# A change to a kernel

A Trainium2 kernel in raw Bass. Each change is traced through the code before it is run; then its result is given, and at the end why.

## The inputs

From the reference program:

~~~python
kernel_name = 'mk_adaln_d1_jaxref_r8_941446'
_drawn_inputs = setup_inputs
def setup_inputs(seed: int=0):
    np.random.seed(seed)
    _w = jnp.asarray
    def _L0_attn_setup():
        import jax, jax.numpy as jnp
        import numpy as np
        B, S, D, DV = (1, 512, 128, 128)
        key = jax.random.key(seed)
        kq, kk, kv, ks, kp = jax.random.split(key, 5)
        return {'q': jax.random.normal(kq, (B, S, D), dtype=jnp.float32), 'k': jax.random.normal(kk, (B, S, D), dtype=jnp.float32), 'v': jax.random.normal(kv, (B, S, DV), dtype=jnp.float32), 'scale_factor': jax.random.normal(ks, (1,), dtype=jnp.float32), 'dropout_p': jax.random.uniform(kp, (1,), dtype=jnp.float32)}
    _L0_attn_in = _L0_attn_setup()
    def _L0_ffn_setup():
        import jax, jax.numpy as jnp
        import numpy as np
        from jax import lax
        D = 128
        H = 512
        E = 8
        TOPK = 2
        key = jax.random.key(seed)
        ks = jax.random.split(key, 7)
        s = 0.02
        return {'x': jax.random.normal(ks[0], (2, 256, D), dtype=jnp.float32), 'W1': jax.random.normal(ks[1], (E, D, H), dtype=jnp.float32) * s, 'b1': jnp.zeros((E, H), dtype=jnp.float32), 'W2': jax.random.normal(ks[2], (E, H, D), dtype=jnp.float32) * s, 'b2': jnp.zeros((E, D), dtype=jnp.float32), 'Wr': jax.random.normal(ks[3], (D, E), dtype=jnp.float32) * s, 'br': jnp.zeros((E,), dtype=jnp.float32)}
    _L0_ffn_in = _L0_ffn_setup()
    _L0_c = _w((lambda *s: np.random.randn(*s).astype(np.float32) * 0.05)(4, 128))
    _L0_wmod = _w((lambda *s: np.random.randn(*s).astype(np.float32) * 0.05)(128, 6 * 128) * 128 ** (-0.5))
    _d = {'L0_attn_q': _L0_attn_in['q'], 'L0_attn_k': _L0_attn_in['k'], 'L0_attn_v': _L0_attn_in['v'], 'L0_attn_scale_factor': _L0_attn_in['scale_factor'], 'L0_attn_dropout_p': _L0_attn_in['dropout_p'], 'L0_ffn_W1': _L0_ffn_in['W1'], 'L0_ffn_b1': _L0_ffn_in['b1'], 'L0_ffn_W2': _L0_ffn_in['W2'], 'L0_ffn_b2': _L0_ffn_in['b2'], 'L0_ffn_Wr': _L0_ffn_in['Wr'], 'L0_ffn_br': _L0_ffn_in['br'], 'L0_c': _L0_c, 'L0_wmod': _L0_wmod}
    _x0 = _d['L0_attn_q']
    _d['L0_attn_q'] = jax.random.normal(jax.random.fold_in(jax.random.key(seed), 1), (4, 1024, 128), dtype=_x0.dtype)
    del _x0
    return _d
def setup_inputs(seed=0):
    import zlib
    import numpy as np
    out = dict(_drawn_inputs(seed))
    spreads = {'L0_ffn_b1': (0.0, 0.8), 'L0_ffn_b2': (0.0, 0.5), 'L0_ffn_br': (0.0, 0.47)}
    factors = {'L0_ffn_W1': 6.13, 'L0_ffn_W2': 5.546, 'L0_ffn_Wr': 3.745}
    for name, (base, spread) in spreads.items():
        noise = np.random.default_rng([zlib.crc32(name.encode()), seed]).standard_normal(out[name].shape)
        drawn = base * np.exp(spread * noise) if base else spread * noise
        out[name] = jnp.asarray(drawn.astype(out[name].dtype))
    for name, factor in factors.items():
        out[name] = (out[name] * factor).astype(out[name].dtype)
    return out
~~~

## The kernel

This version passes the check below.

~~~python
from contextlib import ExitStack
import concourse.bass as bass
from concourse import mybir
ALU = mybir.AluOpType
ACT = mybir.ActivationFunctionType
F32 = mybir.dt.float32
F32R = mybir.dt.float32r
AX_X = mybir.AxisListType.X
P = 128
TG = 4
GT = TG * P
SPLIT = 2
def adaln_block(nc, q, k, v, W1, b1, W2, b2, Wr, br, c, wmod, out):
    B, S, D = q.shape
    T = k.shape[1]
    E, _, H = W1.shape
    MODS = wmod.shape[1] // D
    KC = T // P
    HC = H // P
    NT = B * S // P
    NG = NT // TG
    GB = NG // B
    STEP = S // 4
    EPS = 1e-5
    R = E * HC + E + B
    HB = HC // 2
    EW = 2
    NW = 2 * (E // EW)
    GS = 4
    SA, CA, GA, SB, CB, GBM = range(6)
    assert D == P and T == GT and GB == 2 and MODS == 6 and KC == 4 and H == GT and E == 8
    with ExitStack() as ctx:
        def sb(name, shape, dt=F32):
            return ctx.enter_context(nc.sbuf_tensor(name, shape, dt))
        def sem(name):
            return ctx.enter_context(nc.semaphore(name))
        x_sb = sb("x_sb", [P, NT, D])
        w1hi = sb("w1hi", [P, E, H], F32R)
        w1lo = sb("w1lo", [P, E, H], F32R)
        w2hi = sb("w2hi", [P, E, HC * D], F32R)
        w2lo = sb("w2lo", [P, E, HC * D], F32R)
        h2hi = sb("h2hi", [P, 2 * GT], F32R)
        h2lo = sb("h2lo", [P, 2 * GT], F32R)
        wraw = sb("wraw", [P, 2, EW, H])
        gel = sb("gel", [P, 2, HC, GT])
        sphi = sb("sphi", [P, 2, HC, GT], F32R)
        splo = sb("splo", [P, 2, HC, GT], F32R)
        wm_sb = gel[:, 0, 0:2, :].rearrange("p a b -> p (a b)")[:, 0:MODS * D]
        ks = gel[:, 1, :, :].rearrange("p b (n d) -> p b n d", d=D)
        kT = sb("kT", [P, B * T])
        k_sb = sb("k_sb", [P, KC, D])
        v_sb = sb("v_sb", [P, KC * D])
        vg = sb("vg", [P, B * KC * D])
        pt = sb("pt", [P, KC, GT])
        probs = sb("probs", [P, 2, T])
        xh = sb("xh", [P, 2, TG, D])
        ht = sb("ht", [P, GT])
        h2 = sb("h2", [P, GT])
        acc = sb("acc", [P, GT])
        msk = sb("msk", [P, 2, GT])
        outT = sb("outT", [P, GT])
        gbc = sb("gbc", [P, GS, GT])
        gT = sb("gT", [E, GT])
        ident = sb("ident", [P, P])
        rows = outT[0:R, 0:P]
        ga_raw, ga_abs, ga_sign = acc, msk[:, 0, :], msk[:, 1, :]
        cols = sb("cols", [P, R])
        sil = sb("sil", [P, 3, B])
        mod = sb("mod", [P, MODS, B])
        gsgn = sb("gsgn", [P, 2, B])
        mod_g = sb("mod_g", [P, MODS, NG])
        xk = sb("xk", [B * KC, D])
        xkh = sb("xkh", [B * KC, D])
        kst = sb("kst", [B * KC, 6])
        kmv = sb("kmv", [B * KC, 4])
        kfac = sb("kfac", [P, B, KC])
        wr_sb = sb("wr_sb", [P, E])
        br_sb = sb("br_sb", [P, E])
        st = sb("st", [P, 2, TG, 6])
        mv = sb("mv", [P, 2, TG, 2])
        veps = sb("veps", [P, 2, TG])
        rstd = sb("rstd", [P, 2, TG])
        mhalf = sb("mhalf", [P, TG])
        warm = sb("warm", [P, 2])
        nmax = sb("nmax", [P, TG])
        rsum = sb("rsum", [P, TG])
        rinv = sb("rinv", [P, TG])
        lg = sb("lg", [P, TG, E])
        top = sb("top", [P, TG, 8])
        dlt = sb("dlt", [P, TG, E])
        keep = sb("keep", [P, TG, E])
        ex = sb("ex", [P, TG, E])
        em = sb("em", [P, TG, E])
        esum = sb("esum", [P, TG])
        einv = sb("einv", [P, TG])
        wgt = sb("wgt", [P, TG, E])
        b1c = cols[:, 0:E * HC]
        b2c = cols[:, E * HC:E * HC + E]
        cc = cols[:, E * HC + E:R]
        ps = [ctx.enter_context(nc.psum_tensor(f"ps{i}", [P, GT], F32)) for i in range(8)]
        ps_u, ps_o, ps_s, ps_x = ps[0:4], ps[4], ps[5:7], ps[7]
        ps_k, ps_rows, ps_kfac, ps_mod, ps_ga = ps[0:4], ps[4], ps[5], ps[6], ps[4]
        def first(g):
            return isinstance(g, int) and g == 0
        def scores_bank(n, t):
            return (ps_s[0], ps_s[1], ps_o, ps_u[0])[t] if isinstance(n, int) and n < 2 else ps_s[t % 2]
        def sums_bank(n):
            return ps_u[1] if first(n) else ps_x
        ONE = 1
        rows_in, xk_in, wm_in, k_in, v_in, router_in = map(sem, (
            "rows_in", "xk_in", "wm_in", "k_in", "v_in", "router_in"))
        x_in = [sem(f"x_in{i}") for i in range(B)]
        w_in = [sem(f"w_in{i}") for i in range(NW)]
        names = """zeroed ident_ready rows_T cols_ready cexp c1 crec sil_ready mod_ps mod_copied
            mod_ready mod_step modg_ready k_stat k_aggr k_var k_rstd xkh_ready kfac_ps kfac_ready ks_ready
            ks_ps kT_ready ga_ps ga_copied ga_step vg_ready w_hi w1_split w2_split""".split()
        names += """stat1 aggr1 var1 rstd1 xhat1 ht_ps ht_ready scores_ready nmax_ready exp_done pt_ps pt_ready
            pv_done x2_done rinv_ready stat2 aggr2 var2 rstd2 xhat2 h2_ps h2_ready h2_split
            log_ps lg_ready top_ready dlt_ready keep_ready ex_ready em_ready esum_ready einv_ready
            wgt_ready gT_ps gT_ready""".split()
        s = {n: sem(n) for n in names}
        names = "u_ready gel_ready sp_hi sp_ready o_ready gated added outT_done fin_ps y_done out_done".split()
        m = {n: sem("moe_" + n) for n in names}
        gbc_in = [sem(f"gbc_in{i}") for i in range(GS)]
        x_dram = q.rearrange("b s d -> (b s) d").rearrange("(n p) d -> p n d", p=P)
        xk_dram = q.rearrange("b (j r) d -> (b j) r d", r=STEP)[:, 0, :]
        out_dram = out.rearrange("b s d -> (b s) d").rearrange("(n p) d -> p n d", p=P)
        k_dram = k[0].rearrange("(n p) d -> p n d", p=P)
        v_dram = v[0].rearrange("(n p) d -> p n d", p=P)
        w1_dram = W1.rearrange("e d h -> d e h")
        w2_dram = W2.rearrange("e (c p) d -> p e c d", p=P)
        def piece(w1, w2, i):
            return (w1, w2)[i % 2][:, EW * (i // 2):EW * (i // 2 + 1), :]
        raw = [wraw[:, 0, :, :], wraw[:, 1, :, :], gbc[:, 0:EW, :], gbc[:, EW:GS, :], msk[:, :, :],
               wraw[:, 0, :, :], wraw[:, 1, :, :], wraw[:, 0, :, :]]
        RAW_WAIT = {4: (s["ga_step"], 4),
                    5: (s["w1_split"], 1), 6: (s["w2_split"], 1), 7: (s["w2_split"], 3)}
        def wait_all(eng, loaded, value, *counted):
            counted = [(of, n if isinstance(n, int) else eng.to_reg(n)) for of, n in counted]
            eng.wait_ge(loaded, value)
            for of, n in counted:
                eng.wait_ge(of, n)
        def slot_cols(t, g):
            if isinstance(g, int):
                return t[:, (g % 2) * GT:(g % 2 + 1) * GT]
            return t[:, bass.ts(g % 2, GT)]
        def batch_cols(t, g, width):
            b = g // GB if isinstance(g, int) else g >> (GB - 1)
            return t[:, b * width:(b + 1) * width] if isinstance(g, int) else t[:, bass.ts(b, width)]
        def group_tiles(g):
            return slice(g * TG, (g + 1) * TG) if isinstance(g, int) else bass.ts(g, TG)
        def col_of(mo, g):
            return mod_g[:, mo, g:g + 1] if isinstance(g, int) else mod_g[:, mo, bass.ds(g, 1)]
        def rounds(eng, do):
            do(0, before=False, att=True, inp=True, soft=False)
            with eng.Fori(1, NG - 2) as g:
                do(g, before=True, att=True, inp=True)
            do(NG - 2, before=True, att=True, inp=False)
            do(NG - 1, before=True, att=False, inp=False)
        with nc.Block() as block:
            @block.sync
            def _(sp):
                sp.dma_start(rows[0:E * HC, :], b1.rearrange("e (c p) -> (e c) p", p=P)).then_inc(rows_in, 16)
                sp.dma_start(rows[E * HC:E * HC + E, :], b2).then_inc(rows_in, 16)
                sp.dma_start(rows[E * HC + E:R, :], c).then_inc(rows_in, 16)
                def load_x(i):
                    t = slice(NT // B * i, NT // B * (i + 1))
                    sp.dma_start(x_sb[:, t, :], x_dram[:, t, :]).then_inc(x_in[i], 16)
                def load_w(i):
                    if i in RAW_WAIT:
                        sp.wait_ge(*RAW_WAIT[i])
                    e0 = EW * (i // 2)
                    dst = raw[i]
                    if i % 2 == 0:
                        sp.dma_start(dst, w1_dram[:, e0:e0 + EW, :]).then_inc(w_in[i], 16)
                    else:
                        for j in range(EW):
                            sp.dma_start(dst[:, j, :].rearrange("p (c d) -> p c d", c=HC),
                                         w2_dram[:, e0 + j, :, :]).then_inc(w_in[i], 16)
                load_x(0)
                for i in range(4):
                    load_w(i)
                load_x(1)
                for i in range(4, NW - 1):
                    load_w(i)
                for i in range(2, B):
                    load_x(i)
                def broadcast(g, e):
                    if e == 0:
                        sp.wait_ge(s["gT_ready"], g + 1)
                    if first(g) and e < GS:
                        sp.wait_ge(s["w1_split" if e < EW else "w2_split"], 2)
                    else:
                        sp.wait_ge(m["gated"], E * g + e - GS + 1)
                    sp.dma_start(gbc[:, e % GS, :], gT[e:e + 1, :].unsqueeze(1).to_broadcast([1, P, GT])).then_inc(gbc_in[e % GS], 16)
                def store(g):
                    sp.wait_ge(m["y_done"], g + 1)
                    sp.dma_start(out_dram[:, group_tiles(g), :], x_sb[:, group_tiles(g), :]).then_inc(m["out_done"], 16)
                def round_(g, before, att, inp, soft=True):
                    soft = soft and att
                    for e in range(E):
                        broadcast(g, e)
                        if first(g) and e == GS - 1:
                            load_w(NW - 1)
                    if before:
                        store(g - 1)
                rounds(sp, round_)
                store(NG - 1)
                sp.wait_ge(m["out_done"], 16 * NG)
            @block.gpsimd
            def _(pool):
                pool.memset(mhalf[:, :], -0.5).then_inc(s["zeroed"], 1)
                pool.memset(ident[:, :], 0.0).then_inc(s["zeroed"], 1)
                pool.wait_ge(s["zeroed"], 2)
                pool.affine_select(out=ident[:, :], in_=ident[:, :], compare_op=ALU.not_equal, fill=1.0,
                                   base=0, pattern=[[-1, P]], channel_multiplier=1).then_inc(s["ident_ready"], 1)
                pool.wait_ge(s["k_var"], 1)
                pool.tensor_tensor(kmv[:, 3:4], kmv[:, 2:3], mhalf[0:B * KC, 0:1], ALU.pow).then_inc(s["k_rstd"], 1)
                def root(which, n):
                    pool.wait_ge(s[f"var{which}"], n + 1)
                    pool.tensor_tensor(rstd[:, which - 1, :], veps[:, which - 1, :], mhalf[:, :],
                                       ALU.pow).then_inc(s[f"rstd{which}"], 1)
                def split_w1(i):
                    pool.wait_ge(s["w_hi"], 2 * i + 1)
                    pool.tensor_tensor(piece(w1lo, w2lo, 2 * i), raw[2 * i], piece(w1hi, w2hi, 2 * i).bitcast(F32),
                                       ALU.subtract).then_inc(s["w1_split"], 1)
                def split_input(n):
                    pool.wait_ge(s["h2_ready"], n + 1)
                    pool.tensor_tensor(slot_cols(h2lo, n), h2[:, :], slot_cols(h2hi, n).bitcast(F32),
                                       ALU.subtract).then_inc(s["h2_split"], 1)
                def add(g, e):
                    pool.wait_ge(m["gated"], E * g + e + 1)
                    if e > 1:
                        pool.wait_ge(m["added"], (E - 1) * g + e - 1)
                    pool.tensor_tensor(acc[:, :], acc[:, :], msk[:, e % 2, :], ALU.add).then_inc(m["added"], 1)
                def scale_out(g):
                    wait_all(pool, s["modg_ready"], 1, (m["added"], (E - 1) * (g + 1)), (m["fin_ps"], ONE + g))
                    pool.tensor_tensor(outT[:, :], acc[:, :], col_of(GBM, g).to_broadcast([P, GT]), ALU.mult).then_inc(m["outT_done"], 1)
                root(1, 0)
                pool.wait_ge(v_in, 16)
                pool.wait_ge(s["ga_step"], 4)
                for b in range(B):
                    pool.tensor_tensor(vg[:, b * KC * D:(b + 1) * KC * D].rearrange("p (n d) -> p n d", d=D),
                                       v_sb[:, :].rearrange("p (n d) -> p n d", d=D),
                                       ga_raw[:, b * D:(b + 1) * D].unsqueeze(1).to_broadcast([P, KC, D]),
                                       ALU.mult).then_inc(s["vg_ready"], 1)
                root(1, 1)
                split_w1(0)
                root(2, 0)
                split_input(0)
                for i in range(1, NW // 2):
                    split_w1(i)
                def round_(g, before, att, inp, soft=True):
                    soft = soft and att
                    for e in range(E):
                        if e == 2 and inp:
                            root(1, g + 2)
                        if e == 3 and att:
                            root(2, g + 1)
                        if e == 5 and att:
                            split_input(g + 1)
                        if e > 0:
                            add(g, e)
                    scale_out(g)
                rounds(pool, round_)
            @block.tensor
            def _(pe):
                pe.sem_inc(m["fin_ps"], ONE)
                pe.wait_ge(s["ident_ready"], 1)
                pe.wait_ge(rows_in, 48)
                pe.transpose(ps_rows[:, 0:R], rows, ident[0:R, 0:R]).then_inc(s["rows_T"], 1)
                pe.wait_ge(s["xkh_ready"], 1)
                pe.transpose(ps_kfac[:, 0:B * KC], xkh[:, :], ident[0:B * KC, 0:B * KC]).then_inc(s["kfac_ps"], 1)
                pe.wait_ge(s["sil_ready"], 1)
                pe.wait_ge(wm_in, 16)
                for mo in range(MODS):
                    mm = pe.matmul(ps_mod[:, mo * B:(mo + 1) * B], wm_sb[:, mo * D:(mo + 1) * D], sil[:, 2, :],
                                   start=True, stop=True)
                mm.then_inc(s["mod_ps"], 1)
                for b in range(B):
                    mm = pe.matmul(ps_ga[:, b * D:(b + 1) * D], sil[:, 2, b:b + 1].to_broadcast([P, P]),
                                   wm_sb[:, GA * D:(GA + 1) * D], start=True, stop=True)
                mm.then_inc(s["ga_ps"], 1)
                def turn(to, of):
                    for t in range(TG):
                        mm = pe.transpose(to[:, t * P:(t + 1) * P], of[:, t, :], ident[:, :])
                    return mm
                def turn_keys(b):
                    pe.wait_ge(s["ks_ready"], b + 1)
                    turn(ps_k[b], ks[:, b, :, :]).then_inc(s["ks_ps"], 1)
                def turn_input(n):
                    pe.wait_ge(s["xhat1"], n + 1)
                    if isinstance(n, int) and n == 1:
                        pe.wait_ge(s["pt_ready"], TG)
                    elif not first(n):
                        pe.wait_ge(s["lg_ready"], n)
                    turn(ps_x, xh[:, 0, :, :]).then_inc(s["ht_ps"], 1)
                def scores(n, t):
                    if t == 0:
                        pe.wait_ge(s["ht_ready"], n + 1)
                    if t >= 2 and not (isinstance(n, int) and n < 2):
                        pe.wait_ge(s["exp_done"], TG * n + t - 1)
                    pe.matmul(scores_bank(n, t)[:, :], ht[:, t * P:(t + 1) * P], batch_cols(kT, n, T),
                              start=True, stop=True).then_inc(s["scores_ready"], 1)
                def turn_probs(n, t):
                    pe.wait_ge(s["exp_done"], TG * n + t + 1)
                    if isinstance(n, int) and n == 1 and t < 3:
                        pe.wait_ge(*((s["ht_ready"], 2), (s["h2_ready"], 1), (s["lg_ready"], 1))[t])
                    elif t > 0:
                        pe.wait_ge(s["pt_ready"], TG * n + t)
                    elif not first(n):
                        pe.wait_ge(s["gT_ready"], n)
                    turn(ps_x, probs[:, t % 2, :].rearrange("p (c n) -> p c n", c=KC)).then_inc(s["pt_ps"], 1)
                def sums(n, tiles=range(TG)):
                    pe.wait_ge(s["pt_ready"], TG * n + tiles[-1] + 1)
                    if isinstance(n, int) and n == 1:
                        pe.wait_ge(s["gT_ready"], 1)
                    for t in tiles:
                        for j in range(KC):
                            mm = pe.matmul(sums_bank(n)[:, t * P:(t + 1) * P], pt[:, j, t * P:(t + 1) * P],
                                           batch_cols(vg, n, KC * D)[:, j * D:(j + 1) * D], start=(j == 0), stop=(j == KC - 1))
                    if tiles[-1] == TG - 1:
                        mm.then_inc(s["pv_done"], 1)
                def turn_input2(n, result):
                    pe.wait_ge(s["xhat2"], n + 1)
                    if first(n):
                        pe.wait_ge(s["pt_ready"], TG + 1)
                    if result:
                        pe.wait_ge(m["y_done"], n - 1)
                    turn(ps_x, xh[:, 1, :, :]).then_inc(s["h2_ps"], 1)
                def logits(n):
                    pe.wait_ge(s["h2_ready"], n + 1)
                    if first(n):
                        pe.wait_ge(s["pt_ready"], TG + 2)
                    for t in range(TG):
                        mm = pe.matmul(ps_x[:, t * E:(t + 1) * E], h2[:, t * P:(t + 1) * P], wr_sb[:, :],
                                       start=True, stop=True)
                    mm.then_inc(s["log_ps"], 1)
                def turn_gates(n, inp):
                    pe.wait_ge(s["wgt_ready"], n + 1)
                    if first(n):
                        pe.wait_ge(s["pt_ready"], 2 * TG)
                    else:
                        pe.wait_ge(*(s["ht_ready"], n + 2) if inp else (s["lg_ready"], n + 1))
                    for t in range(TG):
                        mm = pe.transpose(ps_x[0:E, t * P:(t + 1) * P], wgt[:, t, :], ident[:, :])
                    mm.then_inc(s["gT_ps"], 1)
                def turn_out(g, free, count):
                    pe.wait_ge(m["outT_done"], g + 1)
                    pe.wait_ge(free, count)
                    for t in range(TG):
                        mm = pe.transpose(ps_x[:, t * P:(t + 1) * P], outT[:, t * P:(t + 1) * P], ident[:, :])
                    mm.then_inc(m["fin_ps"], 1)
                def up(g, e):
                    if first(g) and e % EW == 0:
                        pe.wait_ge(s["w1_split"], e // EW + 1)
                    if e == 0:
                        pe.wait_ge(s["h2_split"], g + 1)
                    for j in range(HC):
                        if not (first(g) and e == 0):
                            pe.wait_ge(m["gel_ready"], HC * (E * g + e - 1) + j + 1)
                        w = slice(j * P, (j + 1) * P)
                        pe.matmul(ps_u[j][:, :], w1lo[:, e, w], slot_cols(h2hi, g), start=True, stop=False)
                        pe.matmul(ps_u[j][:, :], w1hi[:, e, w], slot_cols(h2lo, g), start=False, stop=False)
                        pe.matmul(ps_u[j][:, :], w1hi[:, e, w], slot_cols(h2hi, g), start=False, stop=True).then_inc(m["u_ready"], 1)
                def down(g, e):
                    i = E * g + e
                    if first(g) and e % EW == 0:
                        pe.wait_ge(s["w2_split"], e // EW + 1)
                    if not (first(g) and e == 0):
                        pe.wait_ge(m["gated"], i)
                    for j in range(HC):
                        if j % HB == 0:
                            pe.wait_ge(m["sp_ready"], 2 * i + j // HB + 1)
                        w, at = slice(j * P, (j + 1) * P), e % 2
                        pe.matmul(ps_o[:, :], w2lo[:, e, w], sphi[:, at, j, :], start=(j == 0), stop=False)
                        pe.matmul(ps_o[:, :], w2hi[:, e, w], splo[:, at, j, :], start=False, stop=False)
                        mm = pe.matmul(ps_o[:, :], w2hi[:, e, w], sphi[:, at, j, :], start=False, stop=(j == HC - 1))
                    mm.then_inc(m["o_ready"], 1)
                turn_input(0)
                turn_keys(0)
                pe.wait_ge(s["kT_ready"], 1)
                pe.wait_ge(s["ga_copied"], 1)
                for tile in range(TG):
                    scores(0, tile)
                turn_probs(0, 0)
                turn_keys(1)
                turn_probs(0, 1)
                turn_keys(2)
                turn_probs(0, 2)
                turn_keys(3)
                pe.wait_ge(s["kT_ready"], 2)
                pe.wait_ge(s["vg_ready"], B)
                sums(0, range(0, 2))
                turn_probs(0, 3)
                sums(0, range(2, 3))
                sums(0, range(3, 4))
                turn_input(1)
                for tile in range(TG):
                    scores(1, tile)
                turn_probs(1, 0)
                turn_input2(0, False)
                turn_probs(1, 1)
                pe.wait_ge(router_in, 32)
                logits(0)
                turn_probs(1, 2)
                turn_probs(1, 3)
                pe.wait_ge(s["kT_ready"], B)
                up(0, 0)
                def round_(g, before, att, inp, soft=True):
                    soft = soft and att
                    n = g + 1
                    for e in range(E):
                        if e == 0:
                            turn_gates(g, att)
                        if soft:
                            if e == 0:
                                scores(n, 0)
                                scores(n, 1)
                            if e == 1:
                                turn_probs(n, 0)
                                scores(n, 2)
                            if e == 2:
                                turn_probs(n, 2)
                        if att:
                            if e == 3:
                                sums(n)
                            if e == 5:
                                turn_input2(n, before)
                            if e == 7 and inp:
                                turn_input(n + 1)
                        if e == 4 and before:
                            turn_out(g - 1, *((s["x2_done"], n + 1) if att else (s["gT_ready"], NG)))
                        if e < E - 1:
                            up(g, e + 1)
                        elif att:
                            up(n, 0)
                        if soft:
                            if e == 1:
                                turn_probs(n, 1)
                                scores(n, 3)
                            if e == 2:
                                turn_probs(n, 3)
                        if att and e == 5:
                            logits(n)
                        down(g, e)
                rounds(pe, round_)
                turn_out(NG - 1, m["y_done"], NG - 1)
            @block.scalar
            def _(act):
                act.dma_start(xk[:, :], xk_dram).then_inc(xk_in, 16)
                act.dma_start(wm_sb, wmod).then_inc(wm_in, 16)
                def table(func, at):
                    act.activation(warm[:, at:at + 1], mhalf[:, 0:1], func)
                act.wait_ge(s["zeroed"], 1)
                table(ACT.Exp, 0)
                act.dma_start(k_sb[:, :, :], k_dram).then_inc(k_in, 16)
                act.dma_start(v_sb[:, :].rearrange("p (n d) -> p n d", d=D), v_dram).then_inc(v_in, 16)
                act.dma_start(wr_sb[:, :], Wr).then_inc(router_in, 16)
                act.dma_start(br_sb[:, :], br.rearrange("(a e) -> a e", a=1).broadcast_to([P, E])).then_inc(router_in, 16)
                act.wait_ge(s["cols_ready"], 1)
                act.activation(sil[:, 0, :], cc, ACT.Exp, scale=-1.0).then_inc(s["cexp"], 1)
                def input_T(n):
                    wait_all(act, s["modg_ready"], 1, (s["ht_ps"], n + 1), *([] if first(n) else [(s["scores_ready"], TG * n)]))
                    act.activation(ht[:, :], ps_x[:, :], ACT.Identity, bias=col_of(SA, n),
                                   scale=col_of(CA, n)).then_inc(s["ht_ready"], 1)
                def exps(n, t):
                    if t == 0 and not first(n):
                        act.wait_ge(s["rinv_ready"], n)
                    act.wait_ge(s["nmax_ready"], TG * n + t + 1)
                    act.activation(probs[:, t % 2, :], scores_bank(n, t)[:, :], ACT.Exp, bias=nmax[:, t:t + 1],
                                   accum_out=rsum[:, t:t + 1]).then_inc(s["exp_done"], 1)
                def probs_T(n, t):
                    act.wait_ge(s["pt_ps"], TG * n + t + 1)
                    act.activation(pt[:, :, t * P:(t + 1) * P], ps_x[:, :].rearrange("p (c n) -> p c n", c=KC),
                                   ACT.Copy).then_inc(s["pt_ready"], 1)
                def input2_T(n):
                    wait_all(act, s["modg_ready"], 1, (s["h2_ps"], n + 1), *([] if first(n) else [(s["h2_split"], n)]))
                    act.activation(h2[:, :], ps_x[:, :], ACT.Identity, bias=col_of(SB, n), scale=col_of(CB, n))
                    act.activation(slot_cols(h2hi, n), ps_x[:, :], ACT.Identity, bias=col_of(SB, n),
                                   scale=col_of(CB, n)).then_inc(s["h2_ready"], 1)
                def gate_exp(n):
                    act.wait_ge(s["dlt_ready"], n + 1)
                    if not first(n):
                        act.wait_ge(s["em_ready"], n)
                    act.activation(ex[:, :, :], dlt[:, :, :], ACT.Exp).then_inc(s["ex_ready"], 1)
                def gates_T(n):
                    act.wait_ge(s["gT_ps"], n + 1)
                    if not first(n):
                        for i in range(GS):
                            act.wait_ge(gbc_in[i], 16 * (E // GS) * n)
                    act.activation(gT[:, :], ps_x[0:E, :], ACT.Copy).then_inc(s["gT_ready"], 1)
                def hi_w(i):
                    act.wait_ge(w_in[i], 16 if i % 2 == 0 else 16 * EW)
                    act.activation(piece(w1hi, w2hi, i), raw[i],
                                   ACT.Copy).then_inc(s["w_hi"], 1)
                def keys_T(b):
                    act.wait_ge(s["ks_ps"], b + 1)
                    act.activation(kT[:, b * T:(b + 1) * T], ps_k[b][:, :], ACT.Copy).then_inc(s["kT_ready"], 1)
                def gelus(g, e):
                    i = E * g + e
                    for j in range(HC):
                        act.wait_ge(m["u_ready"], HC * i + j + 1)
                        if j % HB == 0 and not (first(g) and e < 2):
                            act.wait_ge(m["sp_ready"], 2 * (i - 2) + j // HB + 1)
                        n = e * HC + j
                        act.activation(gel[:, e % 2, j, :], ps_u[j][:, :], ACT.Gelu,
                                       bias=b1c[:, n:n + 1]).then_inc(m["gel_ready"], 1)
                input_T(0)
                act.wait_ge(s["ga_ps"], 1)
                act.activation(ga_raw[:, :], ps_ga[:, :], ACT.Copy).then_inc(s["ga_copied"], 1)
                keys_T(0)
                exps(0, 0)
                exps(0, 1)
                for tile in range(TG):
                    probs_T(0, tile)
                    if tile < 2:
                        exps(0, tile + 2)
                    if tile < B - 1:
                        keys_T(tile + 1)
                input_T(1)
                hi_w(0)
                exps(1, 0)
                hi_w(1)
                exps(1, 1)
                probs_T(1, 0)
                input2_T(0)
                exps(1, 2)
                probs_T(1, 1)
                exps(1, 3)
                gate_exp(0)
                probs_T(1, 2)
                probs_T(1, 3)
                table(ACT.Gelu, 1)
                hi_w(2)
                hi_w(3)
                gelus(0, 0)
                hi_w(4)
                def round_(g, before, att, inp, soft=True):
                    soft = soft and att
                    n = g + 1
                    for e in range(E):
                        if e == 0:
                            gates_T(g)
                        if soft:
                            if e == 1:
                                probs_T(n, 0)
                            if e == 2:
                                probs_T(n, 2)
                        if att:
                            if e == 5:
                                input2_T(n)
                            if e == 7 and inp:
                                input_T(n + 1)
                        if e < E - 1:
                            gelus(g, e + 1)
                        elif att:
                            gelus(n, 0)
                        if soft:
                            if e == 0:
                                table(ACT.Exp, 0)
                                exps(n, 0)
                                exps(n, 1)
                                table(ACT.Gelu, 1)
                            if e == 1:
                                probs_T(n, 1)
                                table(ACT.Exp, 0)
                                exps(n, 2)
                                exps(n, 3)
                                table(ACT.Gelu, 1)
                            if e == 2:
                                probs_T(n, 3)
                        if att and e == 6:
                            table(ACT.Exp, 0)
                            gate_exp(n)
                            table(ACT.Gelu, 1)
                        if first(g) and e < 3:
                            hi_w(5 + e)
                rounds(act, round_)
            @block.vector
            def _(dve):
                dve.wait_ge(s["rows_T"], 1)
                dve.tensor_copy(cols[:, :], ps_rows[:, 0:R]).then_inc(s["cols_ready"], 1)
                dve.wait_ge(xk_in, 16)
                dve.bn_stats(kst[:, :], xk[:, :]).then_inc(s["k_stat"], 1)
                dve.wait_ge(s["k_stat"], 1)
                dve.bn_aggr(kmv[:, 0:2], kst[:, :]).then_inc(s["k_aggr"], 1)
                dve.wait_ge(s["k_aggr"], 1)
                dve.tensor_scalar(kmv[:, 2:3], kmv[:, 1:2], EPS, None, ALU.add).then_inc(s["k_var"], 1)
                dve.wait_ge(s["cexp"], 1)
                dve.tensor_scalar(sil[:, 1, :], sil[:, 0, :], 1.0, None, ALU.add).then_inc(s["c1"], 1)
                dve.wait_ge(s["c1"], 1)
                dve.reciprocal(sil[:, 0, :], sil[:, 1, :]).then_inc(s["crec"], 1)
                dve.wait_ge(s["crec"], 1)
                dve.wait_ge(s["cols_ready"], 1)
                dve.tensor_tensor(sil[:, 2, :], cc, sil[:, 0, :], ALU.mult).then_inc(s["sil_ready"], 1)
                dve.wait_ge(s["k_rstd"], 1)
                dve.tensor_scalar(xkh[:, :], xk[:, :], kmv[:, 0:1], kmv[:, 3:4], ALU.subtract, ALU.mult).then_inc(s["xkh_ready"], 1)
                def modulation():
                    dve.wait_ge(s["mod_ps"], 1)
                    dve.tensor_copy(mod[:, :, :], ps_mod[:, 0:MODS * B].rearrange("p (m b) -> p m b", b=B)).then_inc(s["mod_copied"], 1)
                    dve.wait_ge(s["mod_copied"], 1)
                    dve.tensor_scalar(mod[:, CA, :], mod[:, CA, :], 1.0, None, ALU.add)
                    dve.tensor_scalar(mod[:, CB, :], mod[:, CB, :], 1.0, None, ALU.add)
                    dve.tensor_scalar(gsgn[:, 0, :], mod[:, GBM, :], 0.0, 2.0, ALU.is_ge, ALU.mult).then_inc(s["mod_step"], 1)
                    dve.scalar_tensor_tensor(out=gsgn[:, 1, :], in0=mod[:, GBM, :], scalar=-1.0, in1=mod[:, GBM, :],
                                             op0=ALU.mult, op1=ALU.max).then_inc(s["mod_step"], 1)
                    dve.wait_ge(s["mod_step"], 2)
                    dve.tensor_scalar(gsgn[:, 0, :], gsgn[:, 0, :], -1.0, None, ALU.add).then_inc(s["mod_step"], 1)
                    dve.tensor_scalar(gsgn[:, 1, :], gsgn[:, 1, :], 0.25, None, ALU.max).then_inc(s["mod_step"], 1)
                    dve.wait_ge(s["mod_step"], 4)
                    dve.tensor_tensor(mod[:, GBM, :], gsgn[:, 0, :], gsgn[:, 1, :], ALU.mult).then_inc(s["mod_ready"], 1)
                def modulation_of_groups():
                    dve.wait_ge(s["mod_ready"], 1)
                    for g in range(GB):
                        op = dve.tensor_copy(mod_g[:, :, :].rearrange("p m (b g) -> p m b g", g=GB)[:, :, :, g], mod[:, :, :])
                    op.then_inc(s["modg_ready"], 1)
                def key_factors():
                    dve.wait_ge(s["kfac_ps"], 1)
                    dve.wait_ge(s["mod_ready"], 1)
                    for b in range(B):
                        dve.tensor_scalar(kfac[:, b, :], ps_kfac[:, b * KC:(b + 1) * KC], mod[:, CA, b:b + 1],
                                          mod[:, SA, b:b + 1], ALU.mult, ALU.add).then_inc(s["kfac_ready"], 1)
                def scale_keys(b):
                    dve.wait_ge(k_in, 16)
                    dve.wait_ge(s["kfac_ready"], B)
                    for j in range(KC):
                        op = dve.tensor_scalar(ks[:, b, j, :], k_sb[:, j, :], kfac[:, b, j:j + 1], None, ALU.mult)
                    op.then_inc(s["ks_ready"], 1)
                def ga_rows():
                    dve.wait_ge(s["ga_copied"], 1)
                    dve.tensor_scalar(ga_sign, ga_raw[:, :], 0.0, 2.0, ALU.is_ge, ALU.mult).then_inc(s["ga_step"], 1)
                    dve.scalar_tensor_tensor(out=ga_abs, in0=ga_raw[:, :], scalar=-1.0, in1=ga_raw[:, :],
                                             op0=ALU.mult, op1=ALU.max).then_inc(s["ga_step"], 1)
                    dve.wait_ge(s["ga_step"], 2)
                    dve.tensor_scalar(ga_abs, ga_abs, 0.25, None, ALU.max).then_inc(s["ga_step"], 1)
                    dve.wait_ge(s["ga_step"], 3)
                    dve.scalar_tensor_tensor(out=ga_raw[:, :], in0=ga_sign, scalar=-1.0, in1=ga_abs,
                                             op0=ALU.add, op1=ALU.mult).then_inc(s["ga_step"], 1)
                def tile_of(n, t):
                    if isinstance(n, int):
                        return x_sb[:, TG * n + t, :]
                    return x_sb[:, bass.ds(TG * n + t, 1), :].rearrange("p a d -> p (a d)")
                def stats(which, n):
                    i = which - 1
                    before = [] if first(n) else [(s[f"aggr{which}"], TG * n)]
                    if which == 2:
                        before.append((s["x2_done"], n + 1))
                    wait_all(dve, x_in[0], 16, *before)
                    for t in range(TG):
                        dve.bn_stats(st[:, i, t, :], tile_of(n, t)).then_inc(s[f"stat{which}"], 1)
                    wait_all(dve, x_in[0], 16, (s[f"stat{which}"], TG * n + TG),
                             *([] if first(n) else [(s[f"xhat{which}"], n)]))
                    for t in range(TG):
                        dve.bn_aggr(mv[:, i, t, :], st[:, i, t, :]).then_inc(s[f"aggr{which}"], 1)
                    dve.wait_ge(s[f"aggr{which}"], TG * n + TG)
                    dve.tensor_scalar(veps[:, i, :], mv[:, i, :, 1], EPS, None, ALU.add).then_inc(s[f"var{which}"], 1)
                def normalize(which, n):
                    i = which - 1
                    dve.wait_ge(s[f"rstd{which}"], n + 1)
                    if not first(n):
                        dve.wait_ge(s[("ht_ps", "h2_ps")[i]], n)
                    for t in range(TG):
                        op = dve.tensor_scalar(xh[:, i, t, :], tile_of(n, t), mv[:, i, t, 0:1], rstd[:, i, t:t + 1],
                                               ALU.subtract, ALU.mult)
                    op.then_inc(s[f"xhat{which}"], 1)
                def maxima(n, t):
                    dve.wait_ge(s["scores_ready"], TG * n + t + 1)
                    dve.tensor_reduce(nmax[:, t:t + 1], scores_bank(n, t)[:, :], AX_X, ALU.max,
                                      negate=True).then_inc(s["nmax_ready"], 1)
                def denominators(n):
                    dve.wait_ge(s["exp_done"], TG * (n + 1))
                    if not first(n):
                        dve.wait_ge(s["x2_done"], n)
                    dve.reciprocal(rinv[:, :], rsum[:, :]).then_inc(s["rinv_ready"], 1)
                def residual(n):
                    dve.wait_ge(s["pv_done"], n + 1)
                    dve.wait_ge(s["rinv_ready"], n + 1)
                    for t in range(TG):
                        xt = tile_of(n, t)
                        op = dve.scalar_tensor_tensor(out=xt, in0=sums_bank(n)[:, t * P:(t + 1) * P], scalar=rinv[:, t:t + 1],
                                                      in1=xt, op0=ALU.mult, op1=ALU.add)
                    op.then_inc(s["x2_done"], 1)
                def gate_logits(n):
                    dve.wait_ge(s["log_ps"], n + 1)
                    dve.wait_ge(router_in, 32)
                    dve.tensor_tensor(lg[:, :, :], ps_x[:, 0:TG * E].rearrange("p (t e) -> p t e", e=E),
                                      br_sb[:, :].unsqueeze(1).to_broadcast([P, TG, E]), ALU.add).then_inc(s["lg_ready"], 1)
                    wait_all(dve, router_in, 32, (s["lg_ready"], n + 1))
                    for t in range(TG):
                        op = dve.max(top[:, t, :], lg[:, t, :])
                    op.then_inc(s["top_ready"], 1)
                    dve.wait_ge(s["top_ready"], n + 1)
                    dve.tensor_tensor(dlt[:, :, :], lg[:, :, :], top[:, :, 0:1].to_broadcast([P, TG, E]),
                                      ALU.subtract).then_inc(s["dlt_ready"], 1)
                    dve.tensor_tensor(keep[:, :, :], lg[:, :, :], top[:, :, 1:2].to_broadcast([P, TG, E]),
                                      ALU.is_ge).then_inc(s["keep_ready"], 1)
                def gate_weights(n):
                    dve.wait_ge(s["ex_ready"], n + 1)
                    dve.wait_ge(s["keep_ready"], n + 1)
                    dve.tensor_tensor(em[:, :, :], ex[:, :, :], keep[:, :, :], ALU.mult).then_inc(s["em_ready"], 1)
                    dve.wait_ge(s["em_ready"], n + 1)
                    dve.tensor_reduce(esum[:, :], em[:, :, :], AX_X, ALU.add).then_inc(s["esum_ready"], 1)
                    dve.wait_ge(s["esum_ready"], n + 1)
                    dve.reciprocal(einv[:, :], esum[:, :]).then_inc(s["einv_ready"], 1)
                    dve.wait_ge(s["einv_ready"], n + 1)
                    if not first(n):
                        dve.wait_ge(s["gT_ps"], n)
                    dve.tensor_tensor(wgt[:, :, :], em[:, :, :], einv[:, :].unsqueeze(2).to_broadcast([P, TG, E]),
                                      ALU.mult).then_inc(s["wgt_ready"], 1)
                def split(g, e, half):
                    i = E * g + e
                    c = slice(half * HB, (half + 1) * HB)
                    dve.wait_ge(m["gel_ready"], HC * i + (half + 1) * HB)
                    dve.tensor_copy(sphi[:, e % 2, c, :], gel[:, e % 2, c, :]).then_inc(m["sp_hi"], 1)
                    dve.wait_ge(m["sp_hi"], 2 * i + half + 1)
                    dve.tensor_tensor(splo[:, e % 2, c, :], gel[:, e % 2, c, :], sphi[:, e % 2, c, :].bitcast(F32),
                                      ALU.subtract).then_inc(m["sp_ready"], 1)
                def gate(g, e):
                    i = E * g + e
                    dve.wait_ge(m["o_ready"], i + 1)
                    dve.wait_ge(gbc_in[e % GS], 16 * ((E // GS) * g + e // GS + 1))
                    if e == 0:
                        if not first(g):
                            dve.wait_ge(m["outT_done"], g)
                    elif not (first(g) and e <= 2):
                        dve.wait_ge(m["added"], (E - 1) * g + max(e - 2, 0))
                    dve.scalar_tensor_tensor(out=acc[:, :] if e == 0 else msk[:, e % 2, :], in0=ps_o[:, :],
                                             scalar=b2c[:, e:e + 1], in1=gbc[:, e % GS, :],
                                             op0=ALU.add, op1=ALU.mult).then_inc(m["gated"], 1)
                def finish(g):
                    dve.wait_ge(m["fin_ps"], ONE + g + 1)
                    at = group_tiles(g)
                    dve.tensor_tensor(x_sb[:, at, :], ps_x[:, :].rearrange("p (t d) -> p t d", d=D), x_sb[:, at, :],
                                      ALU.add).then_inc(m["y_done"], 1)
                def split_w2(i):
                    dve.wait_ge(s["w_hi"], 2 * i + 2)
                    dve.tensor_tensor(piece(w1lo, w2lo, 2 * i + 1), raw[2 * i + 1], piece(w1hi, w2hi, 2 * i + 1).bitcast(F32),
                                      ALU.subtract).then_inc(s["w2_split"], 1)
                dve.wait_ge(x_in[0], 16)
                stats(1, 0)
                normalize(1, 0)
                modulation()
                modulation_of_groups()
                key_factors()
                scale_keys(0)
                ga_rows()
                scale_keys(1)
                maxima(0, 0)
                scale_keys(2)
                maxima(0, 1)
                maxima(0, 2)
                scale_keys(3)
                maxima(0, 3)
                stats(1, 1)
                denominators(0)
                normalize(1, 1)
                residual(0)
                stats(2, 0)
                maxima(1, 0)
                split_w2(0)
                normalize(2, 0)
                maxima(1, 1)
                maxima(1, 2)
                maxima(1, 3)
                gate_logits(0)
                gate_weights(0)
                denominators(1)
                split_w2(1)
                split(0, 0, 0)
                split(0, 0, 1)
                for i in range(1, B):
                    dve.wait_ge(x_in[i], 16)
                def round_(g, before, att, inp, soft=True):
                    soft = soft and att
                    n = g + 1
                    for e in range(E):
                        ge, nexte = (g, e + 1) if e < E - 1 else (n, 0)
                        if soft:
                            if e == 0:
                                maxima(n, 0)
                                maxima(n, 1)
                            if e == 1:
                                maxima(n, 2)
                            if e == 2:
                                denominators(n)
                        if att:
                            if e == 2 and inp:
                                stats(1, n + 1)
                            if e == 3:
                                residual(n)
                        if e == 4 and before:
                            finish(g - 1)
                        if att and e == 4:
                            normalize(2, n)
                        if e < E - 1 or att:
                            split(ge, nexte, 0)
                        if soft and e == 1:
                            maxima(n, 3)
                        if att:
                            if e == 5:
                                gate_logits(n)
                            if e == 6 and inp:
                                normalize(1, n + 1)
                            if e == 7:
                                gate_weights(n)
                        if e < E - 1 or att:
                            split(ge, nexte, 1)
                        if first(g) and e in (0, 2):
                            split_w2(2 + e // 2)
                        if first(g) and e == 0:
                            dve.wait_ge(s["w1_split"], 3)
                        gate(g, e)
                        if att and e == 3:
                            stats(2, n)
                rounds(dve, round_)
                finish(NG - 1)
_INS = ['L0_attn_q', 'L0_attn_k', 'L0_attn_v', 'L0_ffn_W1', 'L0_ffn_b1', 'L0_ffn_W2', 'L0_ffn_b2',
        'L0_ffn_Wr', 'L0_ffn_br', 'L0_c', 'L0_wmod']
def kernel(**inputs):
    import numpy as _np
    import concourse.bacc as _bacc
    from concourse import mybir as _mybir
    from concourse.bass_utils import run_bass_kernel_spmd as _run
    nc = _bacc.Bacc("TRN2", target_bir_lowering=False, num_devices=1)
    arrays, args = {}, []
    for name in _INS:
        a = _np.ascontiguousarray(inputs[name])
        arrays[f"in_{name}_dram"] = a
        args.append(nc.dram_tensor(f"in_{name}_dram", a.shape, _mybir.dt.from_np(a.dtype), kind="ExternalInput").ap())
    out = nc.dram_tensor("out_0_dram", inputs['L0_attn_q'].shape, _mybir.dt.float32, kind="ExternalOutput").ap()
    adaln_block(nc, *args, out)
    r = _run(nc, [arrays], core_ids=[0])
    return r.results[0]["out_0_dram"]
~~~

## The check

Each version is built for the chip and then run in the instruction-level simulator with its race detector on. The run must end, and the outputs must be finite and agree with the reference within bounds. A version can fail by a data race, a semaphore race, a deadlock, NaN or inf, wrong values, a read of memory that it has not written, or a refusal by the build. The simulator fills memory that was never written with NaN and refuses most reads of bytes that still belong to an earlier tile.

## Change 1, to the kernel above

~~~diff
--- before.py
+++ after.py
@@ -99,13 +99,13 @@
         cc = cols[:, E * HC + E:R]
         ps = [ctx.enter_context(nc.psum_tensor(f"ps{i}", [P, GT], F32)) for i in range(8)]
         ps_u, ps_o, ps_s, ps_x = ps[0:4], ps[4], ps[5:7], ps[7]
-        ps_k, ps_rows, ps_kfac, ps_mod, ps_ga = ps[0:4], ps[4], ps[5], ps[6], ps[4]
+        ps_k, ps_rows, ps_kfac, ps_mod, ps_ga = (ps[0], ps[1], ps[2], ps[1]), ps[4], ps[5], ps[6], ps[4]
         def first(g):
             return isinstance(g, int) and g == 0
         def scores_bank(n, t):
             return (ps_s[0], ps_s[1], ps_o, ps_u[0])[t] if isinstance(n, int) and n < 2 else ps_s[t % 2]
         def sums_bank(n):
-            return ps_u[1] if first(n) else ps_x
+            return ps_u[3] if first(n) else ps_x
         ONE = 1
         rows_in, xk_in, wm_in, k_in, v_in, router_in = map(sem, (
             "rows_in", "xk_in", "wm_in", "k_in", "v_in", "router_in"))
@@ -246,9 +246,10 @@
                                        ALU.mult).then_inc(s["vg_ready"], 1)
                 root(1, 1)
                 split_w1(0)
+                split_w1(1)
                 root(2, 0)
                 split_input(0)
-                for i in range(1, NW // 2):
+                for i in range(2, NW // 2):
                     split_w1(i)
                 def round_(g, before, att, inp, soft=True):
                     soft = soft and att
@@ -287,6 +288,8 @@
                     return mm
                 def turn_keys(b):
                     pe.wait_ge(s["ks_ready"], b + 1)
+                    if b == 3:
+                        pe.wait_ge(s["kT_ready"], 2)
                     turn(ps_k[b], ks[:, b, :, :]).then_inc(s["ks_ps"], 1)
                 def turn_input(n):
                     pe.wait_ge(s["xhat1"], n + 1)
@@ -386,12 +389,12 @@
                 turn_probs(0, 0)
                 turn_keys(1)
                 turn_probs(0, 1)
+                pe.wait_ge(s["vg_ready"], 1)
+                sums(0, range(0, 1))
                 turn_keys(2)
                 turn_probs(0, 2)
+                sums(0, range(1, 2))
                 turn_keys(3)
-                pe.wait_ge(s["kT_ready"], 2)
-                pe.wait_ge(s["vg_ready"], B)
-                sums(0, range(0, 2))
                 turn_probs(0, 3)
                 sums(0, range(2, 3))
                 sums(0, range(3, 4))
@@ -403,10 +406,12 @@
                 turn_probs(1, 1)
                 pe.wait_ge(router_in, 32)
                 logits(0)
+                pe.wait_ge(s["exp_done"], 2 * TG)
+                up(0, 0)
                 turn_probs(1, 2)
                 turn_probs(1, 3)
                 pe.wait_ge(s["kT_ready"], B)
-                up(0, 0)
+                pe.wait_ge(s["vg_ready"], B)
                 def round_(g, before, att, inp, soft=True):
                     soft = soft and att
                     n = g + 1
@@ -512,16 +517,21 @@
                 keys_T(0)
                 exps(0, 0)
                 exps(0, 1)
-                for tile in range(TG):
-                    probs_T(0, tile)
-                    if tile < 2:
-                        exps(0, tile + 2)
-                    if tile < B - 1:
-                        keys_T(tile + 1)
+                probs_T(0, 0)
+                exps(0, 2)
+                keys_T(1)
+                probs_T(0, 1)
+                exps(0, 3)
+                keys_T(2)
+                probs_T(0, 2)
+                keys_T(3)
+                hi_w(0)
+                probs_T(0, 3)
+                hi_w(1)
                 input_T(1)
-                hi_w(0)
+                hi_w(2)
+                hi_w(3)
                 exps(1, 0)
-                hi_w(1)
                 exps(1, 1)
                 probs_T(1, 0)
                 input2_T(0)
@@ -529,11 +539,9 @@
                 probs_T(1, 1)
                 exps(1, 3)
                 gate_exp(0)
+                table(ACT.Gelu, 1)
                 probs_T(1, 2)
                 probs_T(1, 3)
-                table(ACT.Gelu, 1)
-                hi_w(2)
-                hi_w(3)
                 gelus(0, 0)
                 hi_w(4)
                 def round_(g, before, att, inp, soft=True):
@@ -758,11 +766,11 @@
                 residual(0)
                 stats(2, 0)
                 maxima(1, 0)
-                split_w2(0)
+                maxima(1, 1)
                 normalize(2, 0)
-                maxima(1, 1)
                 maxima(1, 2)
                 maxima(1, 3)
+                split_w2(0)
                 gate_logits(0)
                 gate_weights(0)
                 denominators(1)
~~~

### Trace

1. The diff, in order.
   - `ps_k` becomes banks 0, 1, 2, 1, and `sums_bank(0)` moves from bank 1 to bank 3.
   - Pool runs `split_w1(1)` before `root(2, 0)`, and the later loop starts at 2.
   - `turn_keys(3)` gains a wait on `kT_ready` 2.
   - On PE, `sums(0)` is cut into single tiles behind `vg_ready` 1. The waits on `kT_ready` 2 and `vg_ready` B before it go.
   - On PE, `up(0, 0)` moves ahead of `turn_probs(1, 2)` behind `exp_done` 8. `kT_ready` B now follows it, and so does a `vg_ready` B wait.
   - ACT unrolls the probs/keys loop and moves `hi_w(0..3)` earlier. The Gelu `table` call moves before `probs_T(1, 2)`.
   - DVE swaps `maxima(1, 1)` with `normalize(2, 0)` and moves `split_w2(0)` after `maxima(1, 3)`.

2. Bank 1 now takes keys 1 and then keys 3. Can the second transpose land while `keys_T(1)` reads? The added `if b == 3: pe.wait_ge(s["kT_ready"], 2)` requires two increments. ACT issues `keys_T(0)` then `keys_T(1)`, and the Trainium skill gives ScalarE a strict FIFO queue, so value 2 means `keys_T(1)` has finished. Can PE hang there? Before `keys_T(1)`, ACT needs `pt_ps` 1, `nmax_ready` 3 and `ks_ps` 2. PE has already issued `scores(0, 0..3)`, `turn_probs(0, 0)` and `turn_keys(1)`, and DVE reaches `maxima(0, 2)` with `scores_ready` 3. The wait is met.

3. Bank 3 holds `sums(0)` and no longer holds keys. Banks 4, 5 and 6 carry rows, factors, modulation and scores, and `scores(n, 3)` for n < 2 uses bank 0. Nothing touches bank 3 before the sums. Each tile writes 128 columns with `start=(j == 0)` and finishes its four matmuls before the next group in that bank begins. A later start therefore clears bits only of finished groups; data stay. `pv_done` is incremented once, for the call whose last tile is 3.

4. `sums(0, range(0, 1))` waits for `pt_ready` 1 and `vg_ready` 1. Is one vg increment enough? `batch_cols(vg, 0, KC * D)` takes columns 0 to 511, which Pool writes in the first trip, b = 0; later trips write 512 onward. All four increments come from Pool, and the Trainium skill says an instruction's completion covers all eight cores with the writes landed. The value 1 belongs to b = 0. The next users are `sums(1)`, batch 0 again, then n = 2 in batch 1, after the relocated `vg_ready` B. For pt, tile 0 reads columns 0:128 of each chunk; `probs_T(0, 1)` writes 128:256 meanwhile. Disjoint.

5. Does waiting for vg there close a cycle? Pool needs `ga_step` 4, which DVE makes in `ga_rows` after `scale_keys(0)`. That needs `ga_copied`, which ACT gives just after `input_T(0)`. None of it needs PE past `turn_keys(1)`. PE proceeds to `turn_keys(2)`, `turn_probs(0, 2)` on `exp_done` 3 and `pt_ready` 2, then `sums` tile 1, `turn_keys(3)`, and `turn_probs(0, 3)` on `exp_done` 4 and `pt_ready` 3.

6. The unrolled ACT order is probs 0, exp 2, keys 1, probs 1, exp 3, keys 2, probs 2, keys 3, `hi_w(0)`, probs 3, `hi_w(1)`, `input_T(1)`. `exps(0, 2)` overwrites probs slot 0 after `pt_ps` 1; `exps(0, 3)` overwrites slot 1 after `pt_ps` 2. `keys_T(3)` wants `ks_ps` 4, which needs `kT_ready` 2 and `pt_ready` 2, both earlier on ACT. The `hi_w` pieces depend only on `w_in[0..3]`, and SP loads those four before any gated load. `raw[2]` and `raw[3]` are gbc, whose first broadcasts still wait for `w1_split` 2 and `w2_split` 2.

7. Pool now sits on `w_hi` 3 before `root(2, 0)`. Could ACT need that root before `hi_w(2)`? `hi_w(2)` follows `input_T(1)`, which needs `ht_ps` 2, hence `xhat1` 2, hence `rstd1` 2. `root(1, 1)` precedes both splits. `input_T(1)` also needs `scores_ready` 4, long issued. Then `rstd2` 1 feeds `normalize(2, 0)`, after `maxima(1, 1)`, which needs only `scores_ready` 6; PE issues those scores on `ht_ready` 2. No loop.

8. Moving `split_w2(0)` later delays `w2_split` 1, which gates `load_w(6)` and then `load_x(2)` and `load_x(3)` on SP. DVE waits for those x loads only after `split(0, 0, 1)`. Between, `maxima(1, 2)` and `maxima(1, 3)` need only scores. `split_w2(0)` itself needs `w_hi` 2. `raw[6]` cannot overwrite `raw[1]` before the split. Closed.

9. `up(0, 0)` is the large move: it writes banks 0 to 3.
   - Bank 0: `scores(1, 3)` is read by `maxima(1, 3)` and `exps(1, 3)`. The wait `exp_done` 2 * 4 = 8 is that last exp, which itself waited for `nmax_ready` 8.
   - Banks 1 and 2: their last readers are `keys_T(3)` and `keys_T(2)`, earlier in ACT's FIFO than exp 8. Losing `kT_ready` B before the matmuls opens nothing.
   - Bank 3: `residual(0)` reads it on DVE. `up` waits for `h2_split` 1, from `split_input(0)` on `h2_ready` 1, from `input2_T(0)` on `h2_ps` 1, from `turn_input2(0)` on `xhat2` 1. DVE increments that in `normalize(2, 0)`, after `residual(0)`; normalize also reads the x tiles that residual produced, through `stats(2, 0)` and its `x2_done` wait. Ordered.

10. Does `exp_done` 8 hang PE? ACT before `exps(1, 3)` needs `pt_ps` 6 and `nmax_ready` 8. PE has issued `turn_probs(1, 1)`, which needs `h2_ready` 1, and ACT's `input2_T(0)` comes before `exps(1, 2)`. `logits(0)` needs `pt_ready` 6, before `exps(1, 3)`. Then `gate_exp(0)` waits for DVE's `gate_logits(0)`, fed by `log_ps` 1. `turn_probs(1, 2)` waits for `lg_ready` 1; `turn_probs(1, 3)` for `pt_ready` 7. ACT follows with both `probs_T` copies and then `gelus(0, 0)`. `up(0, 0)` waits on no `gel_ready`. All met.

11. Reuse in round one: `exps(1, 0)` takes slot 0 after `pt_ps` 3; `scores(1, 0..3)` overwrite banks 5, 6, 4, 0 after `ht_ready` 2, later on ACT than exp 4. `probs_T(1, 0)` rewrites pt tile 0 after `pt_ps` 5, behind all `sums(0)` matmuls, and the Trainium skill states matmuls complete in program order. `gelus(0, 0)` writes gel slot 0 over `wm_sb`, whose readers ended before `u_ready` 1. Copy after the Gelu table is safe, since the skill lists copy among the functions in every set.

12. No hunk shows a fault. The riskiest new access is `up(0, 0)` into bank 3 and bank 0, closed by the `h2_split` chain and by `pe.wait_ge(s["exp_done"], 2 * TG)`. The two-user bank 1 is closed by `kT_ready` 2. The arithmetic is unchanged. The forecast is a pass.

Verdict before the run: it passes the check (chance of passing: 91 in 100).

### Result

The version passed the check.

## Why change 1 passed

A near version failed with a data race:

~~~text
PsumBankConflict: PSUM bank conflict (core 0): PE WRITE(ps0) and the earlier Activation READ(ps0) both use PSUM bank 0, partitions 0-31, and nothing orders them: the earlier instruction is Activation instruction #35 and engine PE is only synchronized with Activation instructions through #34.
Prior Instruction I-2036 : ACT Activation wait:S[nmax_ready]>=8 out=[dt.float32@probs_set+512:[[1024, 128], [1, 512]], dt.float32@rsum_set+3:[[4, 128], [1, 1]]] in=[dt.float32@ps0_set:[[512, 128], [1, 512]], dt.float32@nmax_set+3:[[4, 128], [1, 1]], 1, 0] func=ActivationFunctionType.Exp  update:S[exp_done]++1
[cut]
~~~

From that version to this one:

~~~diff
--- before.py
+++ after.py
@@ -407,4 +407,5 @@
                 pe.wait_ge(router_in, 32)
                 logits(0)
+                pe.wait_ge(s["exp_done"], 2 * TG)
                 up(0, 0)
                 turn_probs(1, 2)
~~~

The easiest place to break was bank 0 at the moved `up(0, 0)`. `scores_bank` gives `ps_u[0]` to `scores(1, 3)`, and `exps(1, 3)` reads that bank on ACT. The kernel before the change issued `up(0, 0)` after `turn_probs(1, 3)`, whose `pe.wait_ge(s["exp_done"], TG * n + t + 1)` is 8. The change moves `up(0, 0)` ahead of it, so the added `pe.wait_ge(s["exp_done"], 2 * TG)`, also 8, now does that work.

The near version lacks only this wait. The ordering nearest before `up(0, 0)` is then `pt_ready` `TG + 2` = 6 in `logits(0)`, which is `probs_T(1, 1)`, the ACT instruction just before `exps(1, 3)`. This fits the message: PE is synchronized through #34, while #35, the Exp that waits for `nmax_ready` 8, reads `ps0`. The PE write is likely the first matmul of `up(0, 0)`; the message does not name it beyond `WRITE(ps0)`.

The deciding rule comes from the message: two engines on one PSUM bank and partitions need an order. The Trainium skill's PSUM page says the same per bank and quadrant, and that the hardware does not arbitrate. On a chip: not run.

Bank 3 stays right because `normalize(2, 0)` follows `residual(0)` on DVE and leads to `h2_split` 1. The second key transpose into bank 1 is covered by `kT_ready` 2; `keys_T(3)`, that bank's last reader, is ahead of `exps(1, 3)` on ACT, so `exp_done` 8 covers it for `up(0, 0)`.

The trace in hindsight. The forecast was right. Step 9 decided it: it names `exps(1, 3)` as the last reader of bank 0 and closes it with `exp_done` 8, the wait whose absence fails in the near version. 

Recounted: `nmax_ready` 8, `pt_ready` 6 before `logits(0)`, `scores_ready` 6 for `maxima(1, 1)`, `w_hi` 3 for `split_w1(1)`. The pass settles, for the simulator, the hang questions of steps 2, 5, 7 and 10 and the single `vg_ready` increment of step 4. No step rested on left-out lines.

To carry over. When matmuls into a PSUM bank are moved earlier on PE, list that bank's last reader on each other engine and check that a wait still standing ahead of the matmuls covers it; here the wait was inside `turn_probs(1, 3)`, which the move passed over.
